# A change to a kernel

A Trainium2 kernel in raw Bass. Each change is traced through the code before it is run; then its result is given, and at the end why.

## The inputs

From the reference program:

~~~python
kernel_name = 'mk_perceiver_d1_seqx_r2_0635d6'
~~~

The reference program's inputs, by name, type and shape:

~~~text
x: float32 [32, 32, 1024]
ctx_512: float32 [32, 257, 256]
L0_xattn_Wq: float32 [1024, 1024]
L0_xattn_Wkv_expand: float32 [2048, 256]
L0_xattn_Wout: float32 [1024, 1024]
L0_attn_nu_log: float32 [128]
L0_attn_theta_log: float32 [128]
L0_attn_B_re: float32 [128, 1024]
L0_attn_B_im: float32 [128, 1024]
L0_attn_C_re: float32 [1024, 128]
L0_attn_C_im: float32 [1024, 128]
L0_attn_D: float32 [1024]
L0_ffn_in_gamma: float32 [1024]
L0_ffn_in_beta: float32 [1024]
L0_ffn_agg_w: float32 [1024, 1024]
L0_ffn_agg_b: float32 [1024]
L0_ffn_pn_gamma: float32 [1024]
L0_ffn_pn_beta: float32 [1024]
L0_ffn_d1_w: float32 [1024, 4096]
L0_ffn_d1_b: float32 [4096]
L0_ffn_d2_w: float32 [4096, 1024]
L0_ffn_d2_b: float32 [1024]
L0_ffn_bc_w: float32 [1024, 1024]
L0_ffn_bc_b: float32 [1024]
L0_ffn_gate_w: float32 [1024, 1024]
L0_ffn_gate_b: float32 [1024]
L0_ffn_out_gamma: float32 [1024]
L0_ffn_out_beta: float32 [1024]
~~~

## The kernel

This version passes the check below. Parts that the changes do not touch are left out, as marked.

~~~python
from contextlib import ExitStack
import concourse.bass as bass
from concourse import mybir
F32 = mybir.dt.float32
I32 = mybir.dt.int32
ALU = mybir.AluOpType
ACT = mybir.ActivationFunctionType
AX = mybir.AxisListType
P = 128
BANK = 512
TWO_PI = 6.283185307179586
MASKED = -1.0e38
LN_EPS = 1e-5
FFN_EPS = 1e-6
class Count:
    def __init__(self, sem):
        self.sem, self.n, self.term = sem, 0, 0
    def one(self, instruction, by=1):
        instruction.then_inc(self.sem, by)
        self.n += by
        return self.term + self.n
    def enter(self, turn, per_turn):
        self.start, self.per_turn, self.term = self.n, per_turn, turn * per_turn
    def leave(self, turns):
        assert self.n - self.start == self.per_turn, (self.n - self.start, self.per_turn)
        self.n, self.term = self.start + turns * self.per_turn, 0
def build(nc, x, ctx_512, Wq, Wkv, Wout, nu_log, theta_log, B_re, B_im, C_re, C_im, Dskip,
          in_gamma, in_beta, agg_w, agg_b, pn_gamma, pn_beta, d1_w, d1_b, d2_w, d2_b,
          bc_w, bc_b, gate_w, gate_b, out_gamma, out_beta, out):
    NB, SQ, D = x.shape
    L = ctx_512.shape[2]
    HEADS = 16
    HD = D // HEADS
    KD, KL = D // P, L // P
    BT = P // SQ
    G = NB // BT
    NST = nu_log.shape[0]
    HID = d1_w.shape[1]
    NJ = 4
    W4 = D // NJ
    H4 = HID // NJ
    STEPS = 4
    assert SQ == 32 and P == NST and L == 2 * P and W4 == 256 and H4 == 2 * BANK
    x_t = x.rearrange("b s d -> (b s) d").rearrange("(g p) d -> g p d", p=P)
    out_t = out.rearrange("b s d -> (b s) d").rearrange("(g p) d -> g p d", p=P)
    wo_t = Wout.rearrange("(g p) d -> g p d", p=P)
    with ExitStack() as ctx:
        mem = ctx.enter_context(nc.sbuf_tensor("mem", [P, 53200], F32))
        ps = ctx.enter_context(nc.psum_tensor("ps", [P, 8 * BANK], F32))
        top = [0]
        def take(cols, at=None):
            lo = top[0] if at is None else at
            if at is None:
                top[0] += cols
            assert lo + cols <= 53200, lo + cols
            return mem[:, lo:lo + cols]
        def shaped(ap, **dims):
            return ap.rearrange("p (" + " ".join(dims) + ") -> p " + " ".join(dims), **dims)
        R_WQ = 0
        R_WKV = KD * D
        R_O = R_WKV + KL * 2 * D
        R_WO = R_O + G * D
        R_BC = R_WO + KD * D
        R_T = R_BC + 4 * D
        wqT = shaped(take(KD * D, R_WQ), k=KD, n=D)
        wkvT = shaped(take(KL * 2 * D, R_WKV), k=KL, n=2 * D)
        o_all = shaped(take(G * D, R_O), g=G, n=D)
        woT = shaped(take(KD * D, R_WO), k=KD, n=D)
        bT = shaped(take(2 * D, R_BC), c=2, k=KD, n=NST)
        cT = shaped(take(2 * D, R_BC + 2 * D), c=2, n=D)
        gw = shaped(take(KD * D, R_WO), k=KD, n=D)
        raw = [take(D, R_T + i * D) for i in range(4)]
        qT = shaped(take(D, R_T + 4 * D), c=KD, t=P)
        kT = shaped(take(D, R_T + 5 * D), c=KD, t=P)
        v = take(D, R_T + 6 * D)
        ctx_in = take(L, R_T + 7 * D)
        ctxT = shaped(take(L, R_T + 7 * D + L), k=KL, t=P)
        raw_bc = take(4 * P, R_T + 7 * D + 2 * L)
        top[0] = R_T + 8 * D
        R_U = top[0]
        x_in = take(D)
        xn = take(D)
        xnT = shaped(take(D), k=KD, t=P)
        raw_wo = take(D)
        scores = shaped(take(HEADS * SQ), h=HEADS, k=SQ)
        probs = take(HEADS * SQ)
        probsT = shaped(take(HEADS * P), h=HEADS, q=P)
        o_st = take(D, R_T)
        oT = shaped(take(D, R_T + D), k=KD, t=P)
        xd = take(D, R_U + D)
        x2 = take(D, R_U + 2 * D)
        xd_last = take(D, R_U + 3 * D)
        x2_last = x_in
        x1 = take(D, R_U + 4 * D)
        x1n = take(D, R_U + 5 * D)
        x1nT = shaped(take(D, R_U + 6 * D), k=KD, t=P)
        top[0] = R_U + 7 * D
        R_STATE = top[0]
        state = [shaped(take(2 * BT * 48), c=2, b=BT, t=48) for _ in range(2)]
        stmp = shaped(take(2 * P), c=2, b=BT, t=SQ)
        R_H = top[0]
        hT = shaped(take(2 * P), c=2, b=BT, t=SQ)
        R_SKIP = top[0]
        dskip = take(D)
        zst = take(D, R_U)
        zT = shaped(take(D, R_U + D), k=KD, t=P)
        hid = take(H4, R_T)
        hidT = shaped(take(H4, R_T + D), c=H4 // P, m=P)
        th = take(W4, R_U + 4 * D)
        thb = take(W4, R_U + 4 * D + W4)
        tn = take(W4, R_U + 4 * D + 2 * W4)
        bcast = shaped(take(D, R_U + 5 * D), j=NJ, n=W4)
        gate_out = take(D, R_U + 5 * D)
        gate_bias = take(D, R_U + 6 * D)
        d1_bias = take(H4, R_SKIP)
        spread = shaped(take(G * P, R_STATE), g=G, t=P)
        tT = shaped(take(2 * P, R_H), c=2, m=P)
        back = shaped(take(G * 2 * D, R_WQ), t=G, w=2 * D)
        x_back, gate_back = back[:, :, 0:D], back[:, :, D:2 * D]
        t_z = [take(D, R_WO + i * D) for i in range(6)] + [take(D, R_O + (4 + i) * D) for i in range(2)]
        t_gamma = take(D, R_WO + 6 * D)
        t_beta = take(D, R_WO + 7 * D)
        packed_names = ["in_g", "in_b", "agg_b", "pn_g", "pn_b", "d2_b", "bc_b"]
        packed = {n: take(W4) for n in packed_names}
        ident = take(P)
        same_row = take(P)
        causal = take(SQ)
        group_mask = take(NJ)
        small = take(176)
        mvz = shaped(take(2 * G), g=G, c=2)
        zscale = take(G)
        zshift = take(G)
        SLOT = 2 * D
        ring = [take(SLOT, R_T + (1 + i) * SLOT) for i in range(3)] + [take(SLOT, R_WKV + SLOT)]
        resident = [take(SLOT, R_WQ + i * SLOT) for i in range(4)] + [take(SLOT, R_WKV), take(SLOT, R_U + 2 * D)] \
            + [take(SLOT, R_O + i * SLOT) for i in range(4)] + [take(SLOT, R_BC + i * SLOT) for i in range(2)]
        RING, RES = len(ring), len(resident)
        EARLY = 5
        D1P = 2 * KD
        D2P = HID // P // 2
        PIECES = D1P + D2P
        assert (PIECES - RES) % RING == 0
        s6 = shaped(small[:, 0:12], a=2, c=6)
        mv = small[:, 12:14]
        veps = small[:, 14:15]
        rstd = small[:, 15:16]
        power = small[:, 16:17]
        mx = small[:, 17:33]
        rs = small[:, 33:49]
# ... lines 150 to 155 left out
        s6f = small[:, 101:107]
        s24 = shaped(small[:, 107:131], j=NJ, c=6)
        ssmk = small[:, 131:133]
        powers8 = small[:, 133:141]
# ... lines 160 to 164 left out
        x2_d = nc.dram_tensor("x2_spill", [G, P, D], F32, kind="Internal").ap()
        gate_d = nc.dram_tensor("gate_spill", [G, P, D], F32, kind="Internal").ap()
        def bank(i, cols=BANK):
            return ps[:, i * BANK:i * BANK + cols]
        TA, TB = bank(0), bank(1)
        def sem(name):
            return ctx.enter_context(nc.semaphore(name))
# ... lines 172 to 187 left out
        b_full, b_free = sem("b_full"), sem("b_free")
        var_ready = sem("var_ready")
        rstd_ready = sem("rstd_ready")
        xn_ready = sem("xn_ready")
        qk_full, qk_evac = sem("qk_full"), sem("qk_evac")
# ... lines 193 to 198 left out
        ost_ready = sem("ost_ready")
        y_full, y_read = sem("y_full"), sem("y_read")
        x1_ready = sem("x1_ready")
        x1n_ready = sem("x1n_ready")
        xd_ready = sem("xd_ready")
        bu_full, bu_evac = sem("bu_full"), sem("bu_evac")
        h_ready = sem("h_ready")
        c_full, c_read = sem("c_full"), sem("c_read")
        par_loaded = sem("par_loaded")
        gbias_loaded = sem("gbias_loaded")
# ... lines 209 to 211 left out
        res_in = sem("res_in")
        zv_ready, zr_ready = sem("zv_ready"), sem("zr_ready")
        st_in, st_full = sem("st_in"), sem("st_full")
        tn_ready = sem("tn_ready")
# ... lines 216 to 220 left out
        sig_ready = sem("sig_ready")
        x2_stored = sem("x2_stored")
        res_late = sem("res_late")
        th_loaded, zx_loaded = sem("th_loaded"), sem("zx_loaded")
        gate_stored = sem("gate_stored")
        back_in = [sem(f"back_in{i}") for i in range(2)]
# ... lines 227 to 239 left out
        PER_TILE = 3
        NB1 = NB0 + PER_TILE * G
        N_RING = PIECES - RES
        RESIDENT_Q = [1, 4, 7, 10, 12, 15, 18, 20, 22, 24, 28, 31]
        BC_DONE = 2 * (KD // 2) + STEPS * N_RING
        NB2 = NB1 + 2 * G
        AGG = KD // 2
        chunk_of = [(j, c) for j in range(NJ) for c in range(2)]
        def piece_source(q):
            if q < D1P:
                i, k = divmod(q, KD)
                return d1_w[k * P:(k + 1) * P, :].rearrange("p (j n) -> p j n", j=NJ)[:, :, i * BANK:(i + 1) * BANK]
            c, jp = divmod(q - D1P, 2)
            return d2_w.rearrange("(j c p) n -> p c j n", j=NJ, c=H4 // P)[:, c, 2 * jp:2 * jp + 2, :]
        def as_piece(slot, q):
            return shaped(slot, j=NJ, n=BANK) if q < D1P else shaped(slot, j=2, n=D)
        @block.sync
        def _(sp):
            def load_ctx(g):
                for j in range(BT):
                    sp.dma_start(ctx_in[32 * j:32 * j + SQ, :], ctx_512[g * BT + j, 0:SQ, :])\
                      .then_inc(ctx_loaded, 16)
            def load_prep(g):
                sp.dma_start(raw_wo, wo_t[g, :, :]).then_inc(wo_loaded, 16)
                for n, w in enumerate((C_re, C_im)):
                    sp.dma_start(raw_bc[:, n * P:(n + 1) * P], w[bass.ts(g, P), :]).then_inc(bc_loaded, 16)
                for n, w in enumerate((B_re, B_im)):
                    sp.dma_start(raw_bc[:, (2 + n) * P:(3 + n) * P], w[:, bass.ts(g, P)])\
                      .then_inc(bc_loaded, 16)
            sp.dma_start(x_in, x_t[0, :, :]).then_inc(x_loaded, 16)
            for n in range(KD + 4):
                s = n % 4
# ... lines 272 to 283 left out
            sp.wait_ge(xn_ready, 1)
            sp.dma_start(x_in, x_t[1, :, :]).then_inc(x_loaded, 16)
            sp.dma_start(dskip, Dskip[None, :].broadcast_to([P, D])).then_inc(dskip_loaded, 16)
            def next_tile(it):
                sp.wait_ge(a_free, NA0 + PER_TILE * it + PER_TILE)
                sp.wait_ge(b_free, NB0 + PER_TILE * it + PER_TILE)
                load_ctx(it + 1)
                load_prep(it + 1)
                sp.wait_ge(xn_ready, it + 2)
            with sp.Fori(0, G - 2) as it:
                next_tile(it)
                sp.dma_start(x_in, x_t[it + 2, :, :]).then_inc(x_loaded, 16)
            next_tile(G - 2)
            sp.dma_start(x_in, x_t[0, :, :]).then_inc(x_loaded, 16)
            for name, w in (("in_g", in_gamma), ("in_b", in_beta), ("agg_b", agg_b), ("pn_g", pn_gamma),
                            ("pn_b", pn_beta), ("d2_b", d2_b), ("bc_b", bc_b)):
                for j in range(NJ):
                    sp.dma_start(packed[name][32 * j:32 * j + 32, :],
                                 w[None, j * W4:(j + 1) * W4].broadcast_to([32, W4])).then_inc(par_loaded, 16)
            bc_v = bc_w.rearrange("(n j p) d -> n p j d", j=2, p=P)
            def store_x2(g, x2=x2):
                sp.wait_ge(c_read, 2 * g + 3)
                sp.dma_start(x2_d[g, :, :], x2).then_inc(x2_stored, 16)
            def next_x(g):
                sp.wait_ge(y_read, 2 * g)
                sp.dma_start(x_in, x_t[g, :, :]).then_inc(x_loaded, 16)
            def load_resident(r):
                sp.dma_start(as_piece(resident[r], RESIDENT_Q[r]), piece_source(RESIDENT_Q[r])).then_inc(res_late, 16)
            next_x(1)
            d2_v = d2_w.rearrange("(j c p) n -> p c j n", j=NJ, c=H4 // P)
            with sp.Fori(1, G // 2) as i:
                next_x(2 * i)
                store_x2(2 * i - 2)
                next_x(2 * i + 1)
                store_x2(2 * i - 1)
                sp.wait_ge(ost_ready, 2 * i)
                sp.dma_start(shaped(mem[:, bass.ds(i * SLOT + (R_O - SLOT), SLOT)], j=2, n=D),
                             d2_v[:, bass.ds(i, 1), 0:2, :].rearrange("p c j n -> p (c j) n")).then_inc(res_late, 16)
            sp.wait_ge(ost_ready, G)
            load_resident(EARLY + 4)
            sp.wait_ge(y_full, 2 * G)
            sp.dma_start(gw, gate_w.rearrange("(k p) n -> p k n", p=P)).then_inc(gw_loaded, 16)
            store_x2(G - 2)
            last = x2_d.rearrange("g (b s) d -> (g b) s d", s=SQ)
            old = NB - BT
            sp.wait_ge(xd_ready, G)
            sp.wait_ge(x2_stored, 16 * (G - 1))
            for j in range(NJ):
                sp.dma_start(th[32 * j:32 * j + old, :], last[0:old, SQ - 1, j * W4:(j + 1) * W4])\
                  .then_inc(th_loaded, 16)
            sp.wait_ge(c_read, 2 * G + 1)
            for j in range(NJ):
                sp.dma_start(th[32 * j + old:32 * j + 32, :], x2_last[SQ - 1::SQ, j * W4:(j + 1) * W4])\
                  .then_inc(th_loaded, 16)
            store_x2(G - 1, x2_last)
            sp.wait_ge(c_full, 2 * G)
            load_resident(RES - 2)
            load_resident(RES - 1)
            sp.dma_start(gate_bias, gate_b[None, :].broadcast_to([P, D])).then_inc(gbias_loaded, 16)
            for j in range(NJ):
                sp.dma_start(d1_bias[32 * j:32 * j + 32, :],
                             d1_b[None, j * H4:(j + 1) * H4].broadcast_to([32, H4])).then_inc(gbias_loaded, 16)
            sp.wait_ge(zv_ready, 1)
            load_resident(EARLY)
            with sp.Fori(0, STEPS) as step:
                m = 0
                for q in range(PIECES):
                    if q in RESIDENT_Q:
                        continue
                    s = (AGG + m) % RING
                    sp.wait_ge(slot_used, N_RING * step + AGG + m - RING + 1)
                    sp.dma_start(as_piece(ring[s], q), piece_source(q)).then_inc(slot_in[s], 16)
                    m += 1
            for n in range(AGG):
                m = AGG + STEPS * N_RING + n
                sp.wait_ge(slot_used, m - RING + 1)
                sp.dma_start(shaped(ring[m % RING], j=2, n=D), bc_v[n, :, :, :]).then_inc(slot_in[m % RING], 16)
            sp.wait_ge(g_read, 2 * G + 2)
            sp.dma_start(t_gamma, out_gamma[None, :].broadcast_to([P, D])).then_inc(tail_in, 16)
            sp.dma_start(t_beta, out_beta[None, :].broadcast_to([P, D])).then_inc(tail_in, 16)
            sp.wait_ge(gate_stored, 16 * (G + 1))
            sp.wait_ge(p_full, STEPS)
            for t in range(G):
                if t == 5:
                    sp.wait_ge(slot_used, BC_DONE)
                if t >= 2:
                    sp.wait_ge(back_in[t % 2], 32 * (t // 2))
                sp.dma_start(x_back[:, t, :], x2_d[t, :, :]).then_inc(back_in[t % 2], 16)
                sp.dma_start(gate_back[:, t, :], gate_d[t, :, :]).then_inc(back_in[t % 2], 16)
            for t in range(G):
                sp.wait_ge(fin_ready, t + 1)
                sp.dma_start(out_t[t, :, :], x_back[:, t, :]).then_inc(out_done, 16)
            sp.wait_ge(out_done, 16 * G)
        @block.gpsimd
        def _(pool):
            chain = Count(pool_chain)
            def then(instruction):
                pool.wait_ge(pool_chain, chain.one(instruction))
            def ones_where_zero(ap, base, pattern):
                return nc.gpsimd.affine_select(out=ap, in_=ap, compare_op=ALU.not_equal, fill=1.0, base=base,
                                               pattern=pattern, channel_multiplier=1)
            then(nc.gpsimd.memset(ident, 0.0))
            then(ones_where_zero(ident, 0, [[-1, P]]))
            then(nc.gpsimd.memset(power, -0.5))
            then(nc.gpsimd.memset(powers8, -0.5))
            then(nc.gpsimd.memset(half, 0.5))
            quad = shaped(probsT[:, 0, :], j=BT, k=SQ)
            then(nc.gpsimd.memset(quad, 0.0))
            then(nc.gpsimd.affine_select(out=quad, in_=quad, compare_op=ALU.is_ge, fill=MASKED, base=0,
                                         pattern=[[-SQ, BT], [-1, SQ]], channel_multiplier=1))
            for j in range(BT):
                then(nc.gpsimd.tensor_copy(causal[32 * j:32 * j + 32, :], quad[32 * j:32 * j + 32, j, :]))
            then(nc.gpsimd.memset(probsT, 0.0))
            for u in state:
                then(nc.gpsimd.memset(u, 0.0))
            nc.gpsimd.memset(group_mask, 0.0).then_inc(const_ready, 1)
            def power_of(dst, src, exponent):
                return nc.gpsimd.tensor_tensor(dst, src, exponent, ALU.pow)
            pool.wait_ge(var_ready, 1)
            power_of(rstd, veps, power).then_inc(rstd_ready, 1)
            pool.wait_ge(const_ready, 1)
            for j in range(NJ):
                then(nc.gpsimd.memset(group_mask[32 * j:32 * j + 32, j:j + 1], 1.0))
            then(nc.gpsimd.memset(same_row, 0.0))
            for m in range(1 - NJ, NJ - 1):
                then(ones_where_zero(same_row, 32 * m, [[-1, P]]))
            ones_where_zero(same_row, 32 * (NJ - 1), [[-1, P]]).then_inc(const_ready, 1)
            pool.wait_ge(ssm_pool, 1)
            power_of(gam, ssm[:, 12:13], half).then_inc(gam_ready, 1)
            with pool.Fori(1, G) as g:
                pool.wait_ge(var_ready, g + 1)
                power_of(rstd, veps, power).then_inc(rstd_ready, 1)
            def load_o(g):
                nc.gpsimd.tensor_copy(o_st, o_all[:, g, :]).then_inc(ost_ready, 1)
            def residual(g, xd=xd):
                pool.wait_ge(var_ready, G + g + 1)
                power_of(rstd, veps, power).then_inc(rstd_ready, 1)
                if xd is not xd_last:
                    pool.wait_ge(c_read, 2 * g + 1)
                pool.wait_ge(x1n_ready, g + 1)
                nc.gpsimd.tensor_tensor(xd, x1n, dskip, ALU.mult).then_inc(xd_half, 1)
                pool.wait_ge(xd_half, g + 1)
                nc.gpsimd.tensor_tensor(xd, xd, x1, ALU.add).then_inc(xd_ready, 1)
            pool.wait_ge(dskip_loaded, 16)
            pool.wait_ge(o_evac, 2)
            load_o(0)
            pool.wait_ge(b_full, NB1 + 1)
            load_o(1)
            residual(0)
            with pool.Fori(1, G - 1) as g:
                pool.wait_ge(b_full, NB1 + 2 * g)
                pool.wait_ge(o_evac, 2 * G)
                load_o(g + 1)
                residual(g)
            residual(G - 1, xd_last)
            pool.wait_ge(zv_ready, 1)
            power_of(zscale, vz, powers8).then_inc(zr_ready, 1)
            pool.wait_ge(c_full, 2 * G)
            then(nc.gpsimd.memset(spread, 0.0))
            for j in range(NJ):
                then(ones_where_zero(spread.rearrange("p g (q s) -> p g q s", q=BT), -32 * j,
                                     [[-BT, G], [-1, BT], [0, SQ]]))
            pool.wait_ge(var_ready, 2 * G + 1)
            power_of(rstd, veps, power).then_inc(rstd_ready, 1)
            pool.wait_ge(var_ready, 2 * G + 2)
            power_of(rstd, veps, power).then_inc(rstd_ready, 1)
            with pool.Fori(0, STEPS) as step:
                pool.wait_ge(var_ready, step + (2 * G + 3))
                power_of(rstd, veps, power).then_inc(rstd_ready, 1)
            pool.wait_ge(gate_stored, 16 * (G + 1))
            nc.gpsimd.memset(bcast, 0.0).then_inc(bzero, 1)
            def skipped(t):
                pool.wait_ge(tz_ready, t + 1)
                nc.gpsimd.tensor_tensor(x_back[:, t, :], x_back[:, t, :], t_beta, ALU.add).then_inc(skip_ready, 1)
            pool.wait_ge(tail_in, 32)
            for t in range(G):
                if t + 1 < G:
                    pool.wait_ge(bb_read, 2 * t + 4)
                    pool.wait_ge(tz_ready, t + 2)
                    nc.gpsimd.tensor_tensor(gate_back[:, t + 1, :], gate_back[:, t + 1, :], t_z[t + 1], ALU.add)\
                        .then_inc(z_added, 1)
                skipped(t)
                pool.wait_ge(var_ready, t + (2 * G + STEPS + 3))
                power_of(t_rstd[t % 2], t_rstd[t % 2], power).then_inc(rstd_ready, 1)
        @block.scalar
        def _(act):
            A = Count(a_free)
            qk, vv = Count(qk_evac), Count(v_evac)
            def copy(dst, src):
                return nc.scalar.activation(dst, src, ACT.Copy)
            def bank_a(dst, src=None):
                act.wait_ge(a_full, A.term + A.n + 1)
                A.one(copy(dst, shaped(TA, k=4, n=P) if src is None else src))
            act.dma_start(ssm[:, 0:1], nu_log[:, None]).then_inc(ssm_in, 16)
            act.dma_start(ssm[:, 1:2], theta_log[:, None]).then_inc(ssm_in, 16)
            act.wait_ge(ssm_in, 32)
            nc.scalar.activation(ssm[:, 2:4], ssm[:, 0:2], ACT.Exp).then_inc(ssm_act, 1)
            for m in range(4):
                for r in range(2):
                    n = 4 * m + r
                    if r == 0:
                        act.wait_ge(a_full, A.n + 1)
                        copy(wkvT[:, :, n * P:(n + 1) * P], shaped(TA[:, 0:2 * P], k=KL, n=P))
                    else:
                        A.one(copy(wkvT[:, :, n * P:(n + 1) * P], shaped(TA[:, 2 * P:4 * P], k=KL, n=P)))
            with act.Fori(0, KD // 4) as i:
# ... lines 490 to 493 left out
            def transposed(g):
                bank_a(xnT[:, 0:4, :])
                bank_a(ctxT, shaped(TA[:, 0:L], k=KL, n=P))
            def projected(g):
                for dst in (qT, kT):
                    for f in range(2):
                        act.wait_ge(qk_full, qk.term + qk.n + 1)
                        qk.one(copy(dst[:, 4 * f:4 * f + 4, :], shaped(bank(2 + f), c=4, t=P)))
                    if dst is qT:
                        bank_a(woT[:, 4:8, bass.ts(g, P)])
                for n in range(2):
                    act.wait_ge(v_full, vv.term + vv.n + 1)
                    vv.one(copy(v[:, n * BANK:(n + 1) * BANK], bank(4 + n)))
            def exponentials(g):
                act.wait_ge(shifted_ready, g + 1)
                nc.scalar.activation(probs, scores.rearrange("p h k -> p (h k)"), ACT.Exp,
                                     scale=float(HD) ** -0.5).then_inc(exp_ready, 1)
# ... lines 511 to 535 left out
            def bu(g):
                act.wait_ge(bu_full, g + 1)
                for c in range(2):
                    last = nc.scalar.activation(state[0][:, c, :, 16:16 + SQ],
                                                shaped(bank(6)[:, c * P:(c + 1) * P], b=BT, t=SQ),
                                                ACT.Copy, scale=gam)
                last.then_inc(bu_evac, 1)
# ... lines 543 to 546 left out
                A.enter(g - 1, 2)
                bank_a(x1nT[:, 0:4, :])
                bu(g - 1)
                bank_a(oT[:, 0:4, :])
                A.leave(G - 2)
            bank_a(x1nT[:, 0:4, :])
            bu(G - 2)
            bank_a(x1nT[:, 0:4, :])
            act.wait_ge(h_ready, G - 1)
            bu(G - 1)
            def z_tile(dst, src, t):
                at = slice(t, t + 1) if isinstance(t, int) else bass.ds(t, 1)
                return nc.scalar.activation(dst, src, ACT.Identity, scale=zscale[:, at], bias=zshift[:, at])
            def z_load(t, transposed_before):
                act.wait_ge(b_full, transposed_before)
                act.dma_start(zst, x2_d[t, :, :]).then_inc(zx_loaded, 16)
            def z_norm(t):
                act.wait_ge(zx_loaded, 16 * t + 16)
                z_tile(zst, zst, t).then_inc(z_ready, 1)
            def gate_store(t):
                act.wait_ge(g_read, 2 * t + 4)
                act.dma_start(gate_d[t, :, :], gate_out).then_inc(gate_stored, 16)
            def before_hidden(step):
                bank_a(zT[:, 0:4, :])
                z_load(2 * step + 1, NB2 + 3 * step + 1)
                bank_a(tT, shaped(TA[:, 0:2 * P], c=2, m=P))
                z_norm(2 * step + 1)
                bank_a(zT[:, 0:4, :])
                gate_store(2 * step)
            def hidden(step, more):
                if more:
                    z_load(2 * step + 2, NB2 + 3 * step + 2)
                for i in range(2):
                    act.wait_ge(hsum_ready, 2 * step + i + 1)
                    part = hid[:, i * BANK:(i + 1) * BANK]
                    nc.scalar.activation(part, part, ACT.Gelu).then_inc(hid_ready, 1)
                bank_a(hidT[:, 0:4, :])
                if more:
                    z_norm(2 * step + 2)
                gate_store(2 * step + 1)
            act.wait_ge(x2_stored, 16 * G)
            act.wait_ge(zv_ready, 1)
            z_load(0, NB2)
            act.wait_ge(zshift_ready, 1)
            z_norm(0)
            bank_a(tT, shaped(TA[:, 0:2 * P], c=2, m=P))
            before_hidden(0)
            with act.Fori(0, STEPS - 1) as step:
                A.enter(step, 4)
                hidden(step, True)
                before_hidden(step + 1)
                A.leave(STEPS - 1)
            hidden(STEPS - 1, False)
            bank_a(tT, shaped(TA[:, 0:2 * P], c=2, m=P))
            def sigmoid_and_z(t):
                act.wait_ge(back_in[t % 2], 32 * (t // 2 + 1))
                nc.scalar.activation(gate_back[:, t, :], gate_back[:, t, :], ACT.Sigmoid).then_inc(sig_ready, 1)
                z_tile(t_z[t], x_back[:, t, :], t).then_inc(tz_ready, 1)
            act.wait_ge(g_read, 2 * G + 2)
            for t in range(G):
                sigmoid_and_z(t)
        @block.vector
        def _(dve):
            chain = Count(dve_chain)
            B = Count(b_free)
            def then(instruction):
                dve.wait_ge(dve_chain, chain.one(instruction))
            def bank_b(dst, src=None):
                dve.wait_ge(b_full, B.term + B.n + 1)
                B.one(nc.vector.tensor_copy(dst, shaped(TB, k=4, n=P) if src is None else src))
            def settled():
                dve.sem_inc(passed_dve, 1)
            def moments(src, eps):
                for i in range(2):
                    ins = nc.vector.bn_stats(s6[:, i, :], src[:, i * BANK:(i + 1) * BANK])
                    chain.one(ins) if i == 0 else then(ins)
                settled()
                then(nc.vector.bn_aggr(mv, s6))
                nc.vector.tensor_scalar_add(veps, mv[:, 1:2], eps).then_inc(var_ready, 1)
            def norm(dst, src, n):
                dve.wait_ge(rstd_ready, n + 1)
                return nc.vector.tensor_scalar(dst, src, mv[:, 0:1], rstd, ALU.subtract, ALU.mult)
            def layer_norm(g):
                dve.wait_ge(x_loaded, 16 * g + 16)
                moments(x_in, LN_EPS)
                norm(xn, x_in, g).then_inc(xn_ready, 1)
            layer_norm(0)
            col = [ssm[:, i:i + 1] for i in range(20)]
# ... lines 635 to 679 left out
            def prepared_o(g):
                bank_b(woT[:, 0:4, bass.ts(g, P)])
            def prepared_bc(g):
                dve.wait_ge(b_full, B.term + B.n + 1)
                nc.vector.tensor_copy(cT[:, 0, bass.ts(g, P)], TB[:, 0:P])
                nc.vector.tensor_scalar_mul(cT[:, 1, bass.ts(g, P)], TB[:, P:2 * P], -1.0)
                B.one(nc.vector.tensor_copy(bT[:, :, g, :], shaped(TB[:, 2 * P:4 * P], c=2, n=P)))
            def softmax(g):
                dve.wait_ge(s_full, g + 1)
                mask = causal[:, None, :].broadcast_to([P, HEADS // 2, SQ])
                for e in range(2):
                    ins = tt(scores[:, e::2, :], shaped(bank(6 + e)[:, 0:BANK // 2], h=HEADS // 2, k=SQ), mask, ALU.add)
                    chain.one(ins) if e == 0 else ins.then_inc(s_read, 1)
                dve.wait_ge(s_read, g + 2)
                then(nc.vector.reduce_max(mx, scores, axis=AX.X))
                tt(scores, scores, mx[:, :, None].broadcast_to([P, HEADS, SQ]), ALU.subtract)\
                    .then_inc(shifted_ready, 1)
                dve.wait_ge(exp_ready, g + 1)
                then(nc.vector.reduce_sum(rs, shaped(probs, h=HEADS, k=SQ), axis=AX.X))
                then(nc.vector.reciprocal(ri, rs))
                for j in range(BT):
                    r = slice(32 * j, 32 * j + 32)
                    last = nc.vector.transpose(probsT[r, :, 32 * j:32 * j + SQ], probs[r, :])
                last.then_inc(pT_ready, 1)
            def attention_out(g):
                for n in range(2):
                    dve.wait_ge(o_full, 2 * g + n + 1)
                    tt(o_all[:, g, n * BANK:(n + 1) * BANK], bank(4 + n), ri[:, 8 * n:8 * n + 8, None].broadcast_to([P, 8, HD]), ALU.mult)\
                        .then_inc(o_evac, 1)
# ... lines 709 to 716 left out
            def attend(it, more):
                bank_b(xnT[:, 4:8, :])
                softmax(it)
                prepared_o(it + 1)
                if more:
                    layer_norm(it + 2)
                attention_out(it)
                prepared_bc(it + 1)
# ... lines 725 to 731 left out
            def residual(g, n, meanwhile=None):
                h = slice(n * BANK, (n + 1) * BANK)
                if n == 0:
                    dve.wait_ge(x_loaded, 16 * g + 16 * (G + 1))
                dve.wait_ge(y_full, 2 * g + n + 1)
                tt(x1[:, h], x_in[:, h], bank(2 + n), ALU.add).then_inc(y_read, 1)
                dve.wait_ge(y_read, 2 * g + n + 1)
                settled()
                ins = nc.vector.bn_stats(s6[:, n, :], x1[:, h])
                if n == 0:
                    chain.one(ins)
                    return
                then(ins)
                settled()
                then(nc.vector.bn_aggr(mv, s6))
                nc.vector.tensor_scalar_add(veps, mv[:, 1:2], LN_EPS).then_inc(var_ready, 1)
                if meanwhile:
                    meanwhile()
                norm(x1n, x1, G + g).then_inc(x1n_ready, 1)
            def recurrence(g, before=()):
                dve.wait_ge(bu_evac, g + 2)
                for l in range(5):
# ... lines 754 to 756 left out
                    a, b, nb = (apow[:, l, i:i + 1] for i in range(3))
                    now, old = slice(16, 16 + SQ), slice(16 - s, 16 - s + SQ)
                    to = dst[:, :, :, now] if l < 4 else hT
                    then(stt(stmp.rearrange("p c b t -> p (c b) t"),
                             src.rearrange("p c b t -> p (c b) t")[:, :, old], a,
                             src.rearrange("p c b t -> p (c b) t")[:, :, now], ALU.mult, ALU.add))
                    chain.one(stt(to[:, 0], src[:, 1, :, old], nb, stmp[:, 0], ALU.mult, ALU.add))
                    ins = stt(to[:, 1], src[:, 0, :, old], b, stmp[:, 1], ALU.mult, ALU.add)
                    then(ins) if l < 4 else ins.then_inc(h_ready, 1)
            def add_states(g, first, more, xd=xd, at=4, x2=x2):
                dve.wait_ge(xd_ready, g + 1)
                if not first and x2 is not x2_last:
                    dve.wait_ge(x2_stored, 16 * g)
                for n in range(2):
                    h = slice(n * BANK, (n + 1) * BANK)
                    dve.wait_ge(c_full, 2 * g + n + 1)
                    tt(x2[:, h], xd[:, h], bank(at + n), ALU.add).then_inc(c_read, 1)
                if more:
                    bank_b(oT[:, 4:8, :])
                dve.wait_ge(c_read, 2 * g + 3)
                settled()
                for i in range(2):
                    ins = nc.vector.bn_stats(s6x[:, i, :], x2[:, i * BANK:(i + 1) * BANK])
                    chain.one(ins) if i == 0 else then(ins)
                settled()
                then(nc.vector.bn_aggr(mvx, s6x))
                chain.one(nc.vector.tensor_copy(mvz[:, g, :], mvx))
            dve.sem_inc(c_read, 1)
            residual(0, 0)
            attention_out(G - 1)
            residual(0, 1, lambda: bank_b(oT[:, 4:8, :]))
            def turn(g, first, more):
                bank_b(x1nT[:, 4:8, :])
                dve.wait_ge(xd_ready, g)
                residual(g, 0)
                recurrence(g - 1)
                residual(g, 1)
                add_states(g - 1, first, more)
            turn(1, True, True)
            with dve.Fori(2, G - 1) as g:
                B.enter(g - 2, 2), chain.enter(g - 2, 21)
                turn(g, False, True)
                B.leave(G - 3), chain.leave(G - 3)
            bank_b(x1nT[:, 4:8, :])
            dve.wait_ge(xd_ready, G - 1)
            residual(G - 1, 0)
            residual(G - 1, 1)
            recurrence(G - 2, {1: lambda: bank_b(x1nT[:, 4:8, :])})
            recurrence(G - 1, {4: lambda: dve.wait_ge(c_full, 2 * G - 2)})
            add_states(G - 2, False, False)
            add_states(G - 1, False, False, xd_last, 2, x2_last)
            dve.wait_ge(dve_chain, chain.n)
            ts(vz, mvz[:, :, 1], LN_EPS, None, ALU.add).then_inc(zv_ready, 1)
            dve.wait_ge(zr_ready, 1)
            then(tt(zshift, mvz[:, :, 0], zscale, ALU.mult))
            ts(zshift, zshift, -1.0, None, ALU.mult).then_inc(zshift_ready, 1)
            st_n, p_n = Count(st_in), Count(p_read)
            def packed_norm(dst, src, eps, n, meanwhile=None):
                then(nc.vector.bn_stats(s6f, src))
                st_n.one(tt(s24, s6f[:, None, :].broadcast_to([P, NJ, 6]),
                            group_mask[:, :, None].broadcast_to([P, NJ, 6]), ALU.mult))
                if meanwhile:
                    meanwhile()
                dve.wait_ge(st_full, st_n.term + st_n.n)
                settled()
                then(nc.vector.bn_aggr(mv, bank(7)[:, 0:24]))
                nc.vector.tensor_scalar_add(veps, mv[:, 1:2], eps).then_inc(var_ready, 1)
                then(norm(dst, src, n))
            dve.wait_ge(par_loaded, 16 * 7 * NJ)
            dve.wait_ge(th_loaded, 32 * NJ)
            dve.wait_ge(const_ready, 2)
            packed_norm(tn, th, LN_EPS, 2 * G)
            packed_norm(thb, tn, FFN_EPS, 2 * G + 1)
            then(tt(thb, thb, packed["in_g"], ALU.mult))
            tt(tn, thb, packed["in_b"], ALU.add).then_inc(tn_ready, 1)
            dve.wait_ge(slot_used, AGG)
            then(tt(th, bank(6)[:, 0:W4], packed["agg_b"], ALU.add))
            dve.wait_ge(gbias_loaded, 16 * (1 + NJ))
            dve.sem_inc(g_read, 2)
            dve.sem_inc(gate_stored, 16)
            def gate_sum(t, n):
                h = slice(n * BANK, (n + 1) * BANK)
                dve.wait_ge(g_full, 2 * t + n + 1)
                if n == 0:
                    dve.wait_ge(gate_stored, 16 * t + 16)
                tt(gate_out[:, h], bank(4 + n), gate_bias[:, h], ALU.add).then_inc(g_read, 1)
            def hidden_sum(step, i):
                h = slice(i * BANK, (i + 1) * BANK)
                dve.wait_ge(hp_full, 2 * step + i + 1)
                tt(hid[:, h], bank(2 + i), d1_bias[:, h], ALU.add).then_inc(hsum_ready, 1)
            with dve.Fori(0, STEPS) as step:
                B.enter(step, 3), chain.enter(step, 6), st_n.enter(step, 1)
                packed_norm(tn, th, FFN_EPS, step + 2 * G + 2, lambda: bank_b(zT[:, 4:8, :]))
                then(tt(tn, tn, packed["pn_g"], ALU.mult))
                tt(tn, tn, packed["pn_b"], ALU.add).then_inc(tn_ready, 1)
                then(tt(thb, th, packed["d2_b"], ALU.add))
                gate_sum(2 * step, 0)
                hidden_sum(step, 0)
                gate_sum(2 * step, 1)
                bank_b(zT[:, 4:8, :])
                hidden_sum(step, 1)
                bank_b(hidT[:, 4:8, :])
                for i in range(2):
                    gate_sum(2 * step + 1, i)
                dve.wait_ge(p_full, step + 1)
                then(tt(th, bank(6)[:, 0:W4], thb, ALU.add))
                B.leave(STEPS), chain.leave(STEPS), st_n.leave(STEPS)
            nc.vector.tensor_copy(tn, th).then_inc(tn_ready, 1)
            dve.wait_ge(slot_used, BC_DONE)
            dve.wait_ge(bzero, 1)
            for j in range(NJ):
                r = slice(32 * j, 32 * j + 32)
                last = tt(bcast[r, j, :], bank(6)[r, 0:W4], packed["bc_b"][r, :], ALU.add)
            last.then_inc(bc_ready, 1)
            def gated(t):
                dve.wait_ge(sig_ready, t + 1)
                for n in range(2):
                    h = slice(n * BANK, (n + 1) * BANK)
                    dve.wait_ge(bb_full, 2 * t + n + 1)
                    tt(gate_back[:, t, h], bank(2 + 2 * (t % 2) + n), gate_back[:, t, h], ALU.mult).then_inc(bb_read, 1)
            def finish(t):
                dve.wait_ge(rstd_ready, t + (2 * G + STEPS + 3))
                dve.wait_ge(skip_ready, t + 1)
                dve.wait_ge(centred, t + 1)
                stt(x_back[:, t, :], gate_back[:, t, :], t_rstd[t % 2], x_back[:, t, :], ALU.mult, ALU.add)\
                    .then_inc(fin_ready, 1)
            dve.wait_ge(tail_in, 32)
            gated(0)
            for t in range(G):
# ... lines 886 to 900 left out
                if t >= 2:
                    dve.wait_ge(fin_ready, t - 1)
                nc.vector.tensor_scalar_add(t_rstd[e], t_mv[e][:, 1:2], FFN_EPS).then_inc(var_ready, 1)
                stt(total, total, t_mv[e][:, 0:1], t_gamma, ALU.subtract, ALU.mult).then_inc(centred, 1)
                if t >= 1:
# ... lines 906 to 908 left out
        def _(pe):
            A, B = Count(a_full), Count(b_full)
            def four(fulls, free, dst, blocks):
                if not (isinstance(fulls.term, int) and fulls.term + fulls.n == 0):
                    pe.wait_ge(free, fulls.term + fulls.n)
                for i, b in enumerate(blocks):
                    last = nc.tensor.transpose(dst[:, i * P:(i + 1) * P], b, ident)
                fulls.one(last)
            def bank_a(*blocks):
                four(A, a_free, TA, blocks)
            def bank_b(*blocks):
                four(B, b_free, TB, blocks)
            def cols(ap, *ks):
                return [ap[:, k * P:(k + 1) * P] for k in ks]
            def product(dst, lhsTs, rhss):
                for k, (l, r) in enumerate(zip(lhsTs, rhss)):
                    last = nc.tensor.matmul(dst, l, r, start=(k == 0), stop=(k == len(lhsTs) - 1))
                return last
# ... lines 927 to 938 left out
            def transposes(g):
                pe.wait_ge(xn_ready, g + 1)
                bank_a(*cols(xn, 0, 1, 2, 3))
                bank_b(*cols(xn, 4, 5, 6, 7))
                pe.wait_ge(ctx_loaded, 16 * BT * g + 16 * BT)
                bank_a(*cols(ctx_in, 0, 1))
            def prepare_bc(g):
                pe.wait_ge(bc_loaded, 64 * g + 64)
                bank_b(*cols(raw_bc, 0, 1, 2, 3))
            def heads_product(f, w, acts, ks):
                for c in range(4 * f, 4 * f + 4):
                    last = product(bank(2 + f)[:, (c % 4) * P:(c % 4 + 1) * P],
                                   [w[:, k, c * P:(c + 1) * P] for k in range(ks)],
                                   [acts[:, k, :] for k in range(ks)])
                last.then_inc(qk_full, 1)
            def queries(g, first):
                pe.wait_ge(a_free, A.term + A.n)
                pe.wait_ge(b_free, B.term + B.n)
                for f in range(2):
                    if not first:
                        pe.wait_ge(qk_evac, 4 * g - 1 + f)
                    heads_product(f, wqT, xnT, KD)
                    if f == 0:
                        pe.wait_ge(wo_loaded, 16 * g + 16)
                        bank_b(*cols(raw_wo, 0, 1, 2, 3))
                bank_a(*cols(raw_wo, 4, 5, 6, 7))
            def keys(g):
                for f in range(2):
                    pe.wait_ge(qk_evac, 4 * g + f + 1)
                    heads_product(f, wkvT, ctxT, KL)
            def values(g, first):
                for n in range(2):
                    if not first:
                        pe.wait_ge(o_evac, 2 * g - 1 + n)
                    product(bank(4 + n), [ctxT[:, k, :] for k in range(KL)],
                            [wkvT[:, k, D + n * BANK:D + (n + 1) * BANK] for k in range(KL)]).then_inc(v_full, 1)
            def score(g):
                pe.wait_ge(qk_evac, 4 * g + 4)
                pe.wait_ge(s_read, g + 1)
                pe.sem_inc(passed_pe, 1)
                for c in range(KD):
                    for e in range(2):
                        for j in range(BT):
                            r, t = slice(64 * e, 64 * e + HD), slice(32 * j, 32 * j + SQ)
                            last = nc.tensor.matmul(bank(6 + e)[t, c * SQ:(c + 1) * SQ], qT[r, c, t], kT[r, c, t],
                                                    start=True, stop=True)
                last.then_inc(s_full, 1)
            def weighted(g):
                pe.wait_ge(pT_ready, g + 1)
                pe.wait_ge(v_evac, 2 * g + 2)
                for n in range(2):
                    for h in range(8 * n, 8 * n + 8):
                        last = nc.tensor.matmul(bank(4 + n)[:, (h % 8) * HD:(h % 8 + 1) * HD], probsT[:, h, :],
                                                v[:, h * HD:(h + 1) * HD], start=True, stop=True)
                    last.then_inc(o_full, 1)
# ... lines 994 to 1008 left out
            def load_o(g):
                pe.wait_ge(ost_ready, g + 1)
                bank_a(*cols(o_st, 0, 1, 2, 3))
                bank_b(*cols(o_st, 4, 5, 6, 7))
            def project(g, n, first=False):
                if not first:
                    pe.wait_ge(y_read, 2 * g - 1 + n)
                product(bank(2 + n), [oT[:, k, :] for k in range(KD)],
                        [woT[:, k, n * BANK:(n + 1) * BANK] for k in range(KD)]).then_inc(y_full, 1)
            def transpose_x1n(g):
                pe.wait_ge(x1n_ready, g + 1)
                bank_a(*cols(x1n, 0, 1, 2, 3))
                bank_b(*cols(x1n, 4, 5, 6, 7))
            def inputs(g):
                pe.wait_ge(bu_evac, g + 1)
                pe.wait_ge(a_free, A.term + A.n)
                pe.wait_ge(b_free, B.term + B.n)
                for c in range(2):
                    last = product(bank(6)[:, c * P:(c + 1) * P], [bT[:, c, k, :] for k in range(KD)],
                                   [x1nT[:, k, :] for k in range(KD)])
                last.then_inc(bu_full, 1)
            def outputs(g, first, at=4):
                pe.wait_ge(h_ready, g + 1)
                for n in range(2):
                    if not first:
                        pe.wait_ge(c_read, 2 * g + n)
                    product(bank(at + n), [hT[:, c].rearrange("p b t -> p (b t)") for c in range(2)],
                            [cT[:, c, n * BANK:(n + 1) * BANK] for c in range(2)]).then_inc(c_full, 1)
# ... lines 1037 to 1052 left out
            def turn(g):
                transpose_x1n(g - 1)
                project(g, 0)
                inputs(g - 1)
                project(g, 1)
                outputs(g - 1, False)
                load_o(g + 1)
# ... lines 1060 to 1069 left out
            outputs(G - 2, False)
            pe.wait_ge(y_read, 2 * G)
            outputs(G - 1, True, 2)
            pe.wait_ge(const_ready, 2)
            fills = [Count(s) for s in slot_in]
            used = Count(slot_used)
            def stats(n):
                pe.wait_ge(st_in, n)
                nc.tensor.matmul(bank(7)[:, 0:24], same_row, small[:, 107:131], start=True, stop=True)\
                    .then_inc(st_full, 1)
            def transposed_thought(n):
                pe.wait_ge(tn_ready, n)
                bank_a(*cols(tn, 0, 1))
            def streamed(s):
                fills[s].n += 16
                pe.wait_ge(slot_in[s], fills[s].term + fills[s].n)
            def rows_product(n0):
                for n in range(AGG):
# ... lines 1088 to 1090 left out
                    for c in range(2):
                        k = 2 * n + c
                        for j in range(NJ):
                            last = nc.tensor.matmul(bank(6)[32 * j:32 * j + 32, 0:W4],
                                                    tT[:, k % 2, 32 * (k // 2):32 * (k // 2) + 32],
                                                    piece[:, c, j * W4:(j + 1) * W4],
                                                    start=(k == 0), stop=(k == KD - 1))
                    used.one(last)
# ... lines 1099 to 1105 left out
            def z_transposes(t):
                pe.wait_ge(z_ready, t + 1)
                bank_a(*cols(zst, 0, 1, 2, 3))
                bank_b(*cols(zst, 4, 5, 6, 7))
            def gate_product(t, u):
                n, k = divmod(u, KD)
                if k == 0:
                    pe.wait_ge(g_read, 2 * t + n + 1)
                last = nc.tensor.matmul(bank(4 + n), zT[:, k, :], gw[:, k, n * BANK:(n + 1) * BANK],
                                        start=(k == 0), stop=(k == KD - 1))
                if k == KD - 1:
                    last.then_inc(g_full, 1)
            def gates(t, lo, hi):
                for u in range(lo, hi):
                    gate_product(t, u)
            def next_piece(q, m):
                if q in RESIDENT_Q:
                    return as_piece(resident[RESIDENT_Q.index(q)], q), m
                streamed((AGG + m) % RING)
                return as_piece(ring[(AGG + m) % RING], q), m + 1
            with pe.Fori(0, STEPS) as step:
# ... lines 1127 to 1138 left out
                for q in range(D1P):
# ... lines 1140 to 1142 left out
                    piece, m = next_piece(q, m)
                    for j in range(NJ):
                        last = nc.tensor.matmul(bank(2 + i)[32 * j:32 * j + 32, :],
                                                tT[:, k % 2, 32 * (k // 2):32 * (k // 2) + 32],
# ... lines 1147 to 1168 left out
                for q in range(D1P, PIECES):
# ... lines 1170 to 1173 left out
                    for jj in range(2):
                        j = 2 * jp + jj
                        for n in range(NJ):
                            last = nc.tensor.matmul(bank(6)[32 * n:32 * n + 32, 0:W4],
                                                    hidT[:, c, 32 * j:32 * j + 32],
                                                    piece[:, jj, n * W4:(n + 1) * W4],
                                                    start=(c == 0 and j == 0), stop=(q == PIECES - 1 and jj == 1))
                    if q == PIECES - 1:
# ... lines 1182 to 1201 left out
_INS = ["x", "ctx_512", "L0_xattn_Wq", "L0_xattn_Wkv_expand", "L0_xattn_Wout", "L0_attn_nu_log",
# ... lines 1203 to 1206 left out
def kernel(**inputs):
# ... lines 1208 to 1213 left out
    for name in _INS:
        a = _np.ascontiguousarray(inputs[name])
        arrays[f"in_{name}_dram"] = a
        args.append(nc.dram_tensor(f"in_{name}_dram", a.shape, _mybir.dt.from_np(a.dtype), kind="ExternalInput").ap())
    shape = inputs["x"].shape
    args.append(nc.dram_tensor("out_0_dram", shape, _mybir.dt.float32, kind="ExternalOutput").ap())
# ... lines 1220 to 1223 left out
~~~

## The check

Each version is built for the chip and then run in the instruction-level simulator with its race detector on. The run must end, and the outputs must be finite and agree with the reference within bounds. A version can fail by a data race, a semaphore race, a deadlock, NaN or inf, wrong values, a read of memory that it has not written, or a refusal by the build. The simulator fills memory that was never written with NaN and refuses most reads of bytes that still belong to an earlier tile. The race detector takes semaphore waits and drains, with what follows from them, as order. Queue order serves between TensorE's matmuls and transposes, except in the row-tile case below; on another engine it does not order a compute instruction's write after an earlier compute instruction's read, whatever the distance. It also counts as data races, when nothing orders them, two engines on one PSUM bank and 32-partition quadrant, reads included; two matmuls from different row tiles of one tiling mode into one bank and quadrant; and two Pool instructions in which different Q7 cores both read or both write the same 16 partitions, the cores being counted from each operand's start partition. A wait on an engine's compute instruction covers its earlier compute instructions. Most reads of SBUF or PSUM bytes last written under another tensor's name are refused, padding included.

## Change 1, to the kernel above

~~~diff
--- before.py
+++ after.py
@@ -323,18 +323,19 @@
             load_resident(EARLY + 4)
             sp.wait_ge(y_full, 2 * G)
             sp.dma_start(gw, gate_w.rearrange("(k p) n -> p k n", p=P)).then_inc(gw_loaded, 16)
-            store_x2(G - 2)
             last = x2_d.rearrange("g (b s) d -> (g b) s d", s=SQ)
-            old = NB - BT
+            old = NB - 2 * BT
             sp.wait_ge(xd_ready, G)
-            sp.wait_ge(x2_stored, 16 * (G - 1))
+            sp.wait_ge(x2_stored, 16 * (G - 2))
             for j in range(NJ):
                 sp.dma_start(th[32 * j:32 * j + old, :], last[0:old, SQ - 1, j * W4:(j + 1) * W4])\
                   .then_inc(th_loaded, 16)
-            sp.wait_ge(c_read, 2 * G + 1)
-            for j in range(NJ):
-                sp.dma_start(th[32 * j + old:32 * j + 32, :], x2_last[SQ - 1::SQ, j * W4:(j + 1) * W4])\
-                  .then_inc(th_loaded, 16)
+            for g, tile in ((G - 2, x2), (G - 1, x2_last)):
+                sp.wait_ge(c_read, 2 * g + 3)
+                for j in range(NJ):
+                    sp.dma_start(th[32 * j + g * BT:32 * j + (g + 1) * BT, :],
+                                 tile[SQ - 1::SQ, j * W4:(j + 1) * W4]).then_inc(th_loaded, 16)
+            store_x2(G - 2)
             store_x2(G - 1, x2_last)
             sp.wait_ge(c_full, 2 * G)
             load_resident(RES - 2)
@@ -438,15 +439,15 @@
             residual(G - 1, xd_last)
             pool.wait_ge(zv_ready, 1)
             power_of(zscale, vz, powers8).then_inc(zr_ready, 1)
+            pool.wait_ge(var_ready, 2 * G + 1)
+            power_of(rstd, veps, power).then_inc(rstd_ready, 1)
+            pool.wait_ge(var_ready, 2 * G + 2)
+            power_of(rstd, veps, power).then_inc(rstd_ready, 1)
             pool.wait_ge(c_full, 2 * G)
             then(nc.gpsimd.memset(spread, 0.0))
             for j in range(NJ):
                 then(ones_where_zero(spread.rearrange("p g (q s) -> p g q s", q=BT), -32 * j,
                                      [[-BT, G], [-1, BT], [0, SQ]]))
-            pool.wait_ge(var_ready, 2 * G + 1)
-            power_of(rstd, veps, power).then_inc(rstd_ready, 1)
-            pool.wait_ge(var_ready, 2 * G + 2)
-            power_of(rstd, veps, power).then_inc(rstd_ready, 1)
             with pool.Fori(0, STEPS) as step:
                 pool.wait_ge(var_ready, step + (2 * G + 3))
                 power_of(rstd, veps, power).then_inc(rstd_ready, 1)
@@ -823,7 +824,7 @@
                 nc.vector.tensor_scalar_add(veps, mv[:, 1:2], eps).then_inc(var_ready, 1)
                 then(norm(dst, src, n))
             dve.wait_ge(par_loaded, 16 * 7 * NJ)
-            dve.wait_ge(th_loaded, 32 * NJ)
+            dve.wait_ge(th_loaded, 48 * NJ)
             dve.wait_ge(const_ready, 2)
             packed_norm(tn, th, LN_EPS, 2 * G)
             packed_norm(thb, tn, FFN_EPS, 2 * G + 1)
~~~

### Trace

1. Hunks in order.
   - SP, first part: `store_x2(G - 2)` leaves its old place. `old` becomes `NB - 2 * BT`, and the wait on `x2_stored` drops from `16 * (G - 1)` to `16 * (G - 2)`.
   - SP, second part: a loop over `(G - 2, x2), (G - 1, x2_last)` copies last rows from SBUF into `th` after a `c_read` wait per tile. Both stores follow it.
   - Pool: two `rstd` powers move ahead of the `c_full` wait and the building of `spread`.
   - DVE: the `th_loaded` wait goes from `32 * NJ` to `48 * NJ`.

2. Sizes. W4 = 256 gives D = 1024, and SQ = 32 gives BT = 4. The steps use gate tiles 0..7 (`2 * step + 1` with STEPS = 4), so G = 8 and NB = 32. Then `old` = 24, which is tiles 0..5.

3. Do the `th` rows tile correctly? For j, the first copy fills rows 32j..32j+23 from `last[0:24, 31, ...]`. Tile 6 fills 32j+24..32j+27 and tile 7 fills 32j+28..32j+31. Each source `tile[31::32, ...]` is partitions 31, 63, 95, 127, four rows with the partition step in dim 0, the same form that `x2_last` had. All 32 rows are written once.

4. Is the DRAM read ordered after its writes? The SP loop runs i = 1, 2, 3 and issues stores 0..5, so the count can reach 96 at this point. The wait is 16 * 6 = 96, the full sum of everything issued, so no later store can fill it. Stores 0..5 have landed, and rows 0..23 lie inside them.

5. Is `th` free that early? `th` sits at R_U + 4D, over `x1`. The last reader of `x1` is Pool's `tensor_tensor(xd, xd, x1, ALU.add)` of residual(7), which raises `xd_ready` to 8. `sp.wait_ge(xd_ready, G)` stays in front. DVE's own reads of `x1` precede `x1n_ready`, which Pool waited for.

6. Are tiles 6 and 7 finished when copied? `c_read` starts with one `sem_inc` and gains 2 per tile. After tile 6 it is 15 = 2 * 6 + 3, and after tile 7 it is 17 = 2 * 7 + 3. Both new waits match, and DVE writes tile 7 to `x2_last`, so `x2` keeps tile 6.

7. Count on `th_loaded`: 4 + 4 + 4 DMAs at 16 make 192, and 48 * 4 = 192. DVE waits for the whole sum.

8. Pool hunk: can it deadlock? `var_ready` 17 comes from DVE's first packed_norm, which needs `zr_ready` (Pool gives it just before), `par_loaded`, `th_loaded`, `const_ready` and PE's `stats`. None of the printed ones needs `spread`. `c_full` = 16 comes from PE without Pool's later work. The second power then meets `var_ready` 18, after DVE has used the first `rstd`. The wait on `c_full` still stands before the memset over the state area, and the step loop's `rstd_ready` increments still come after `spread` in Pool's program. No cycle appears.

9. The moved store took a wait with it. The old code issued store 6 and then executed `sp.wait_ge(x2_stored, 16 * (G - 1))`, which meant that store 6 had finished reading `x2`. Who next writes those bytes? `x2` is R_U + 2D..3D. `resident[5]` is `take(SLOT, R_U + 2 * D)` with SLOT = 2D, so it covers `x2` and `xd_last`. EARLY = 5, so `load_resident(EARLY)` writes it.

10. Which waits stand between on SP now? The order is: four `th` copies reading `x2`, wait `c_read` 17, four copies reading `x2_last`, store 6 reading `x2`, store 7 reading `x2_last`, wait `c_full` 16, loads of residents 10 and 11, bias loads, `sp.wait_ge(zv_ready, 1)`, then `load_resident(EARLY)`. SP waits on neither `x2_stored` 112 or 128 nor `th_loaded`.

11. Does `zv_ready` or `c_full` carry the order indirectly? DVE raises `zv_ready` after add_states(7). In add_states(6) it waits for `x2_stored` 16 * 6 = 96, which excludes store 6. In add_states(7) the test `x2 is not x2_last` fails, so there is no such wait. The `th_loaded` wait of DVE comes after `zv_ready`. `c_full` 16 comes from PE's outputs(7), which waits for `h_ready` and `y_read`. ACT does wait for `x2_stored` 16 * G, but nothing from that point returns to SP before `load_resident(EARLY)`. So store 6 and the four copies out of `x2` remain open against the write.

12. Does sharing the SP queue close it? The Trainium skill's DMA page says that two DMAs through the same engine are not ordered, that nothing orders them across the 16 engines, and that the ordering an author has is the completion semaphore. Its same-queue guarantee about earlier reads is that a later descriptor's completion shows them done; that says nothing for a later write which itself does the damage. The shapes differ as well: the `th` copies have four partitions a side and so use few engines, whereas the 128-partition resident load spreads over 16. The check does not count queue order as ordering a write after an earlier read. The suspicion stands.

13. Is `x2_last` exposed likewise? `zst` overlays it, and ACT's `z_load(0)` writes there after `x2_stored` 128, the sum that includes store 7. The copies from `x2_last` precede that store on the queue, so the wait covers completion of a later DMA, unlike the case in step 11. `resident[5]` does not reach R_U.

14. Weighing. Row indices, counts and the Pool order hold. The fault is the write of `resident[5]` over `x2` with store 6 and the tile-6 copies into `th` unfinished as far as any wait shows. A race detector that goes by waits should report it on any schedule, before a value goes wrong. The remaining doubt is whether DMAs of one queue are credited with order by the detector. The forecast is a data race on the `x2` bytes.

Verdict before the run: it fails with a data race (chance of passing: 21 in 100).

### Result

The version failed with a data race.

~~~text
RaceCondition: Single-core race (core 0)
WRITE(mem) without proper synchronization with prior op READ(mem) that updates th_loaded to 80, but this WRITE only waited on th_loaded >= 0. Both are SDMA packets (numbered per (queue, engine) ring, over the whole run, in the order their producers registered them): prior is packets on HWDGE queue of SP (qSPDynamicHW) engines 0,1,2,3 (#144 on engine 0); current is packets on HWDGE queue of SP (qSPDynamicHW) engines 0,1,2,3,4,5,6,7,8,9,10,11,12,13,14,15 (#161 on engine 0): the two DMAs spray these bytes over their engines differently (or the simulator does not know which engine moves which byte [cut]
Prior Instruction I-280 :  SP DMACopy wait:S[c_read]>=15 out=[dt.float32@mem_set+1321856:[[53200, 4], [1, 256]]] in=[dt.float32@mem_set+1692208:[[1702400, 4], [1, 256]]] queue=qSPDynamicHW mode=Copy oob_is_err=True cce_op=AluOpType.bypass single_packet=False ant_dge_precooked=False  update:S[th_loaded]+=16
Current Instruction I-302 :  SP DMACopy wait:S[zv_ready]>=1 out=[dt.float32@mem_set+43008:[[53200, 128], [512, 4], [1, 512]]] in=[dt.float32@in_L0_ffn_d1_w_dram_set+3670528:[[1024, 512], [1, 1], [1, 512]]] queue=qSPDynamicHW mode=Copy oob_is_err=True cce_op=AluOpType.bypass single_packet=False ant_dge_precooked=False  update:S[res_late]+=16
~~~

## Trying a fix

Steps 9 to 11 found it: I-280, the first tile-6 copy (`th_loaded` 80), reads `x2` at column 43008, and I-302, `load_resident(EARLY)`, writes there after only `zv_ready`. SP must await all `th` copies and stores before that load; store 6 has the same gap.

~~~diff
--- before.py
+++ after.py
@@ -346,4 +346,6 @@
                              d1_b[None, j * H4:(j + 1) * H4].broadcast_to([32, H4])).then_inc(gbias_loaded, 16)
             sp.wait_ge(zv_ready, 1)
+            sp.wait_ge(th_loaded, 48 * NJ)
+            sp.wait_ge(x2_stored, 16 * G)
             load_resident(EARLY)
             with sp.Fori(0, STEPS) as step:
~~~

SP now waits for 192 on `th_loaded` and 128 on `x2_stored`, the full sums of twelve copies and eight stores, so every DMA read of `x2` has ended before `resident[5]` is written. All of them are issued earlier on SP, so no cycle arises and no later increment can fill either count. The early tile copies and the direct loads into `th` keep their new order. What remains is a second fault in left-out lines, such as a use of `spread` that relied on Pool's old order. Chance of passing: 89 in 100.

The patched version passed the check.

The run confirms that the patch cures the reported race; it was not run on a chip. The change stays whole. The message names no store 6, so "store 6 has the same gap" is unshown: store 6 and the load both take 128 partitions, and where they spread alike over the rings, each ring puts the store's read before the load's write. "SP must await all `th` copies and stores" is wider than the readers of `x2`: tile-7 copies and store 7 are awaited because they share the counts. `load_resident(EARLY)` gives up overlap with them. No run dropped either wait or tested the Pool hunk alone.

## Why change 1 failed

Within one ring, one queue of one DMA engine, a later packet's write comes after an earlier packet's read. Nothing is ordered across engines, by the Trainium skill's DMA page, so the semaphore must do it where the two DMAs spread differently.

In the passing kernel no `th` copy read `x2`. Store 6 did, and `sp.wait_ge(x2_stored, 16 * (G - 1))` covered it.

Here `load_resident(EARLY)` follows the new tile-6 copies with no wait on `th_loaded`. The message puts the copy on engines 0 to 3, and by the page's swizzle partition 31 is written by engine 7, so a chip could put weights into `th`; not run.

The trace in hindsight. The forecast was right. Steps 9 to 11 decided it: the overlap of `resident[5]` with `x2`, no wait on `th_loaded` before that load, and no indirect order through `zv_ready`.

Step 12 is right that the shapes differ, but too broad about one queue: inside one ring a later write does follow an earlier read. That order is missing here because the copy and the load spread differently over the engines, which also answers the doubt of step 14.

Steps 11 and 14 also call store 6 open; no run shows that, since ring order may hold it. Step 8 partly rested on left-out PE lines.

To carry over. When a completion wait is moved or dropped, or a new DMA read of a buffer is added, find the next write of those bytes and check that each read is ordered before it, by a wait that covers the read's completion, directly or through another engine. Between two DMAs of one queue, ring order also puts an earlier read before a later write, but only where the same DMA engine moves those bytes in both.
